# A change to a kernel

A Trainium2 kernel in raw Bass. Each change is traced through the code before it is run; then its result is given, and at the end why.

## The inputs

From the reference program:

~~~python
kernel_name = 'mk_perceiver_d1_seqx_r4_2d76fa'
~~~

The reference program's inputs, by name, type and shape:

~~~text
x: float32 [64, 32, 256]
ctx_1024: float32 [64, 257, 256]
L0_xattn_w_q: float32 [256, 1024]
L0_xattn_w_k: float32 [256, 1024]
L0_xattn_w_v: float32 [256, 1024]
L0_xattn_w_o: float32 [1024, 256]
L0_attn_Wq: float32 [256, 256]
L0_attn_Wk: float32 [256, 256]
L0_attn_Wv: float32 [256, 256]
L0_attn_Wo: float32 [256, 256]
L0_attn_bo: float32 [256]
L0_ffn_w_gate: float32 [704, 256]
L0_ffn_w_up: float32 [704, 256]
L0_ffn_w_down: float32 [256, 704]
~~~

## The kernel

This version passes the check below. Parts that the changes do not touch are left out, as marked.

~~~python
from collections import namedtuple
from contextlib import ExitStack, contextmanager
import concourse.bass as bass
from concourse import mybir
P = 128
ALU = mybir.AluOpType
ACT = mybir.ActivationFunctionType
F32 = mybir.dt.float32
U32 = mybir.dt.uint32
BF16 = mybir.dt.bfloat16
AX_X = mybir.AxisListType.X
LN_EPS = 1e-5
# ... lines 13 to 21 left out
class Chain:
    def __init__(self, eng, sem, per_tile):
        self.eng, self.sem, self.per_tile = eng, sem, per_tile
    def begin(self, tile):
        self.base, self.n = tile * self.per_tile, 0
    def __call__(self, ins):
# ... lines 28 to 30 left out
        self.eng.wait_ge(self.sem, self.base + self.n)
# ... lines 32 to 34 left out
    def sync(self):
        self.eng.wait_ge(self.sem, self.base + self.n)
    def end(self):
        assert self.n == self.per_tile, (self.n, self.per_tile)
def perceiver_layer(nc, x, ctx_1024, xw_q, xw_k, xw_v, xw_o, sw_q, sw_k, sw_v, sw_o, sb_o,
                    w_gate, w_up, w_down, out):
    B, SQ, D = x.shape
    SK = ctx_1024.shape[1]
    XI = xw_q.shape[1]
    F = w_gate.shape[0]
    H = 16
    XD, SD = XI // H, D // H
    N = B * SQ
    T = N // P
    BT = P // SQ
    KD = D // P
    XP = XI // P
    FC = -(-F // P)
    FR = F - (FC - 1) * P
    NB, FB = D // QBLK, F // QBLK
# ... lines 55 to 62 left out
    with ExitStack() as ctx:
        def sb(name, shape, dt=F32):
            return ctx.enter_context(nc.sbuf_tensor(name, shape, dt))
        def sem(name):
            return ctx.enter_context(nc.semaphore(name))
        banks = ctx.enter_context(nc.psum_tensor("bank", [P, 8, 512], F32))
        bank = [banks[:, i, :] for i in range(4)]
        bank2345, bank45, bank67 = banks[:, 2:6, :], banks[:, 4:6, :], banks[:, 6:8, :]
        x_dram = x.rearrange("b s d -> (b s) d").rearrange("(t p) d -> p t d", p=P)
        out_dram = out.rearrange("b s d -> (b s) d").rearrange("(t p) d -> p t d", p=P)
        y_scratch = nc.dram_tensor("y_scratch", (N, D), F32, kind="Internal").ap()
        ident = sb("ident", [P, P])
        xwq = sb("xwq", [P, KD, XI])
        xwk = sb("xwk", [P, KD, XI])
        xwv = sb("xwv", [P, KD, XI])
        xwo = sb("xwo", [P, XP, D])
        swq, swk, swv, swo = (sb(n, [P, KD, D]) for n in ("swq", "swk", "swv", "swo"))
        bo_rows = sb("bo_rows", [P, D])
        wgT = sb("wgT", [P, KD, F])
        wuT = sb("wuT", [P, KD, F])
        wdT = sb("wdT", [P, FC, D])
        neg_half = sb("neg_half", [P, T])
        key_mask = sb("key_mask", [P, SK])
        causal_rows = sb("causal_rows", [P, BT, SQ], BF16)
# ... lines 87 to 89 left out
        xall = sb("xall", [P, T, D])
# ... lines 91 to 94 left out
        WS = WB * QBLK
# ... lines 96 to 98 left out
        n_xn = sb("n_xn", [P, D])
        n_xnT = sb("n_xnT", [P, KD, P])
        a_qT = sb("a_qT", [P, KD, P])
        a_kb = sb("a_kblocks", [P, KD, BT, RH, SQ])
# ... lines 103 to 106 left out
        a_o = sb("a_o", [P, D])
        a_oT = sb("a_oT", [P, KD, P])
        a_res = sb("a_res", [P, D])
        f_stats, f_mv, f_ve, f_rstd = sb("f_stats", [P, 6]), sb("f_mv", [P, 2]), sb("f_ve", [P, 1]), \
            sb("f_rstd", [P, 1])
        f_xn = sb("f_xn", [P, D])
        f_grid_x = sb("f_grid_x", [P, D])
# ... lines 114 to 116 left out
        f_xq = sb("f_xq", [P, D])
# ... lines 118 to 121 left out
        f_out = sb("f_out", [P, D])
# ... lines 123 to 135 left out
        w_gate_at, w_up_at, w_down_at = 0, FC * D, 2 * FC * D
        SLAB = BT * SK * D // P
        wt_bank = (bank45[:, 0, :], bank45[:, 1, :], bank67[:, 0, :])
        groups = []
        for at, dst in ((w_gate_at, wgT), (w_up_at, wuT)):
            for k in range(KD):
                for c0, c1 in ((0, 4), (4, FC)):
                    n = min(c1 * P, F) - c0 * P
                    groups.append(([(at + c * D + k * P, P, min(P, F - c * P), (c - c0) * P)
                                    for c in range(c0, c1)], P, n, dst[:, k, c0 * P:c0 * P + n]))
        for c0 in range(0, FC, 2):
            for rows, cs in ((P, [c for c in (c0, c0 + 1) if F - c * P >= P]),
                             (FR, [c for c in (c0, c0 + 1) if F - c * P < P])):
                if cs:
                    groups.append(([(w_down_at + k * F + c * P, rows, P, (i * KD + k) * P)
                                    for i, c in enumerate(cs) for k in range(KD)], rows, len(cs) * D,
                                   wdT[0:rows, cs[0]:cs[-1] + 1, :].rearrange("p c d -> p (c d)")))
        ahead = {}
        def mark(eng):
            ahead[eng.engine] = eng.mark_branch_hint_location()
        @contextmanager
        def failed(eng):
            eng.wait_ge(s_known, 1)
            flag = eng.value_load(needs_all_keys[0:1, 0:1], min_val=0, max_val=1)
            name = f"all_keys_{eng.engine.value}"
            branch = eng.br_cond(flag, f"{name}_begin", f"{name}_end")
            branch.branch_hint(ahead[eng.engine])
            with nc.body(f"{name}_begin", valid_engines=bass.OrderedEngineSet([eng.engine])):
                yield
                eng.br(f"{name}_end")
# ... lines 166 to 183 left out
        def weight_slice(w_step, n):
            w_step.begin(n)
            cols = w_raw[:, bass.ds(n * WS, WS)]
            w_step(nc.vector.tensor_scalar(w_cur[:], cols, 1.0, None, ALU.mult))
# ... lines 188 to 190 left out
            round_blocks(nc, w_step, w_xn[:], w_pow[:], w_scale[:], WB,
                         cols.rearrange("p (n e) -> p n e", e=QBLK), s_wq)
            w_step.end()
        def turn_over(n, out):
            for _ in range(n):
                nc.tensor.matmul(out, ident[:], ident[:], start=True, stop=True)
        def cross_attention():
            with ExitStack() as st1:
                def psb(name, shape, dt=F32):
                    return st1.enter_context(nc.sbuf_tensor("x_" + name, shape, dt))
                NAT = 3
                c_first = psb("keys_in_rows", [P, NAT, D])
                crows = psb("first_keys", [P, KD, T - NAT, BT, SQ])
                call = psb("first_keysT", [P, KD, T - NAT, BT, SQ])
                stats, mv = psb("ln_stats", [P, T, 6]), psb("ln_mv", [P, T, 2])
                ve, rstd = psb("ln_ve", [P, T]), psb("ln_rstd", [P, T])
                xn = psb("xn", [P, D])
                xcT = psb("xcT", [P, 2 * KD, P])
                qT = psb("qT", [P, XP, P])
                kb = psb("k_blocks", [P, XP, BT, 2, SQ])
                v = psb("v", [P, XI])
                pr = psb("probs", [P, H, SQ])
                pm, psum_, pinv = psb("pmax", [P, H]), psb("psum", [P, H]), psb("pinv", [P, H])
                pT = psb("probsT", [P, H, SQ])
                oT = psb("oT", [P, XP, BT, SQ])
                slab = psb("ctx_slab", [P, SLAB])
                wk_abs = f_work[:].rearrange("p c f -> p (c f)")[:, 0:KD * XI].rearrange("p (k n) -> p k n", k=KD)
                ones = psb("ones", [P, 2])
                pair_rows = psb("pair_rows", [P, 2])
                q_red, q_top = psb("q_red", [P, XP]), psb("q_top", [P, XP])
                c_red = psb("c_red", [P, 1])
                tops = psb("tops", [P, 2])
                tops_all = psb("tops_all", [1, 2])
                reach = psb("reach", [P, XP])
                twice = psb("twice_bound", [1, 1])
                PARTS = ((0, 1), (1, 6), (6, T))
                NPARTS, KPARTS = ((0, 1), (1, NAT)), ((NAT, 6), (6, 11), (11, T))
                s_const, s_const_ready = sem("const_steps"), sem("const_ready")
                s_ident = sem("ident_ready")
                s_zeroed, s_blank = sem("pads_zeroed"), sem("k_blocks_zeroed")
                s_w = sem("ffn_weights_loaded")
# ... lines 232 to 243 stand in the diff
                s_o, s_oc = sem("out_ready"), sem("oT_ready")
                s_y, s_x1 = sem("y_projected"), sem("x1_ready")
                s_sl, s_slu, s_qu = sem("slab_loaded"), sem("slab_watched"), sem("queries_watched")
                s_d, s_dc = sem("softmax_steps"), sem("slab_steps")
                s_wabs, s_col = sem("wk_abs_ready"), sem("wk_columns_summed")
                s_colc = sem("column_sums_copied")
                s_reach, s_hb = sem("reach_ready"), sem("head_bound_ready")
                s_fin = sem("bound_steps")
                s_tops, s_topsall = sem("tops_ready"), sem("tops_turned")
                s_topsread = sem("tops_read")
# ... lines 254 to 259 stand in the diff
                        t0, t1 = PARTS[part]
                        sp.dma_start(xall[:, t0:t1, :], x_dram[:, t0:t1, :]).then_inc(s_x[part], 16)
                    def load_key_rows(part):
                        t0, t1 = NPARTS[part]
                        for f in range(BT):
                            sp.dma_start(c_first[f * SQ:(f + 1) * SQ, t0:t1, :],
                                         ctx_heads[f, 0:SQ, t0:t1, :]).then_inc(s_c0[part], 16)
                    def load_keys(part, n):
                        t0, t1 = KPARTS[part]
                        k, g = n // (P // 32), n % (P // 32)
                        at = k * P + g * 32
                        sp.dma_start(crows[g * 32:(g + 1) * 32, k, t0 - NAT:t1 - NAT, :, :],
                                     ctx_blocks[0:SQ, t0:t1, :, at:at + 32]).then_inc(s_c[part], 16)
                    def load_weight(dst, w, done):
                        sp.dma_start(dst[:], w.rearrange("(c p) n -> p c n", p=P)).then_inc(done, 16)
# ... lines 275 to 283 stand in the diff
                    load_weight(xwv, xw_v, s_vw)
                    load_weight(xwo, xw_o, s_ow)
                    load_slab(0)
                    load_rows(2)
                    sp.wait_ge(s_zeroed, 1)
                    for at, w in ((w_gate_at, w_gate), (w_up_at, w_up)):
                        dst = w_raw[:, at:at + FC * D].rearrange("p (c d) -> p c d", c=FC)
                        sp.dma_start(dst[:, 0:FC - 1, :],
                                     w[0:(FC - 1) * P, :].rearrange("(c p) d -> p c d", p=P)).then_inc(s_w, 16)
                        sp.dma_start(dst[0:FR, FC - 1, :], w[(FC - 1) * P:F, :]).then_inc(s_w, 16)
                    sp.dma_start(w_raw[:, w_down_at:w_down_at + KD * F].rearrange("p (c f) -> p c f", c=KD),
                                 w_down.rearrange("(c p) f -> p c f", p=P)).then_inc(s_w, 16)
# ... lines 296 to 309 left out
                def pool_program(pool, rest):
                    def masks():
                        nc.gpsimd.memset(ones[:], 1.0)
                        nc.gpsimd.memset(pair_rows[:], 0.0)
                        step(nc.gpsimd.memset(key_mask[:], 0.0))
                        for g in range(HG):
                            rows = slice(g * SQ, (g + 1) * SQ)
# ... lines 317 to 322 left out
                    def blanks():
# ... lines 324 to 326 left out
                        nc.gpsimd.memset(w_raw[FR:P, w_gate_at + (FC - 1) * D:w_gate_at + FC * D], 0.0)
                        nc.gpsimd.memset(w_raw[FR:P, w_up_at + (FC - 1) * D:w_up_at + FC * D], 0.0)\
# ... lines 329 to 336 left out
                        step(nc.gpsimd.affine_select(out=causal_rows[0:SQ], in_=causal_rows[0:SQ],
                                                     compare_op=ALU.is_ge, fill=NEG_HUGE, base=0,
                                                     pattern=[[0, BT], [1, SQ]], channel_multiplier=-1))
# ... lines 340 to 353 left out
                    step(nc.gpsimd.memset(ident[:], 0.0))
                    nc.gpsimd.affine_select(out=ident[:], in_=ident[:], compare_op=ALU.not_equal, fill=1.0,
                                            base=0, pattern=[[-1, P]], channel_multiplier=1).then_inc(s_ident, 1)
                    step(nc.gpsimd.memset(neg_half[:], -0.5))
                    for part, (t0, t1) in enumerate(PARTS):
                        pool.wait_ge(s_ve, part + 1)
                        nc.gpsimd.tensor_tensor(rstd[:, t0:t1], ve[:, t0:t1], neg_half[:, t0:t1],
                                                ALU.pow).then_inc(s_rstd, 1)
                        if part == 0:
                            masks()
                            blanks()
                    step.end()
                    roots(pool, 0)
# ... lines 367 to 380 stand in the diff
                        last.then_inc(s_t, 1)
                    def project_q(t):
                        if not (isinstance(t, int) and t == 0):
                            pe.wait_ge(s_x1, t)
                        for j in range(XP):
                            for k in range(KD):
                                last = nc.tensor.matmul(bank67[:, j // 4, (j % 4) * P:(j % 4 + 1) * P],
# ... lines 388 to 396 stand in the diff
                                                        start=(k == 0), stop=(k == KD - 1))
                        last.then_inc(s_k, 1)
                    def scores(t):
                        pe.wait_ge(s_qc, t + 1)
                        pe.wait_ge(s_kc, t + 1)
                        pe.wait_ge(s_kca, t + 1)
                        for j in range(XP):
                            for b in range(BT):
                                last = nc.tensor.matmul(bank[0][b * SQ:(b + 1) * SQ, j * 2 * SQ:(j + 1) * 2 * SQ],
                                                        qT[:, j, b * SQ:(b + 1) * SQ],
                                                        kb[:, j, b].rearrange("p h k -> p (h k)"),
                                                        start=True, stop=True, tile_position=(0, b * SQ))
                        last.then_inc(s_s, 1)
                    def project_v(t, last_o):
                        if last_o is not None:
                            pe.wait_ge(s_oc, last_o)
                        for half in range(2):
                            for k in range(KD):
                                last = nc.tensor.matmul(bank45[:, half, :], xcT[:, KD + k, :],
                                                        xwv[:, k, half * 512:(half + 1) * 512],
                                                        start=(k == 0), stop=(k == KD - 1))
                        last.then_inc(s_v, 1)
                    def weigh(t, spread):
# ... lines 420 to 424 left out
                        for h in range(H):
                            j, half = h // 2, (h % 2) * XD
                            for b in range(BT):
                                rows = slice(b * SQ, (b + 1) * SQ)
                                last = nc.tensor.matmul(bank2345[half:half + XD, b, j * SQ:(j + 1) * SQ],
                                                        v[rows, h * XD:(h + 1) * XD], pT[rows, h, :],
                                                        start=True, stop=True, tile_position=(b * SQ, half))
                        last.then_inc(s_o, 1)
                    def output(t):
                        pe.wait_ge(s_oc, t + 1)
                        for j in range(XP):
# ... lines 436 to 460 stand in the diff
                        project_q(t + 1)
                        weigh(t, t + 1)
                        scores(t + 1)
                        project_v(t + 1, t + 1)
                        turn(t + 2)
                        output(t)
                    tile_step(0)
                    with pe.Fori(1, T - 2) as t:
                        tile_step(t)
                    def turn_weights(n0, n1):
                        for n in range(n0, n1):
# ... lines 472 to 474 left out
                            for src, m, r, col in parts:
                                last = nc.tensor.transpose(wt_bank[n % len(wt_bank)][0:m, col:col + r],
                                                           w_raw[0:r, src:src + m], ident[0:r, 0:r])
                            last.then_inc(s_wt, 1)
                    project_k(T - 1)
# ... lines 480 to 488 left out
                    project_v(T - 1, T - 1)
                    rest.project_v(0, None)
# ... lines 491 to 499 left out
                    nc.tensor.matmul(bank45[0:XP, 0, 0:2], reach[:], pair_rows[:], start=True, stop=True)\
# ... lines 501 to 504 left out
                    rest.project_v(1, None)
                    rest.scores(1)
                    pe.wait_ge(s_tops, 1)
                    for i in range(2):
                        last = nc.tensor.transpose(bank45[0:1, 1, i * P:(i + 1) * P], tops[:, i:i + 1], ident[:])
                    last.then_inc(s_topsall, 1)
                    rest.output(0)
                    pe.wait_ge(s_wq, NS)
                    pe.wait_ge(s_topsread, 1)
                    pe.wait_ge(s_x1, T + 1)
                    turn_weights(0, 6)
                    rest.turn_xn(2)
                    rest.values(1)
                    rest.project_qk(2, 2)
                    turn_weights(6, len(groups))
                    rest.project_v(2, None)
                    rest.turn_o(1)
                def act_program(act, rest):
                    def turned(src):
# ... lines 524 to 530 stand in the diff
                    def copy_q(t):
                        act.wait_ge(s_q, t + 1)
                        act.wait_ge(s_qu, t + 1)
                        nc.scalar.copy(qT[:].rearrange("p (a j) n -> p a (j n)", a=2), bank67[:]).then_inc(s_qc, 1)
                    def exp(t):
                        act.wait_ge(s_sh, t + 1)
                        nc.scalar.activation(pr[:], pr[:], ACT.Exp).then_inc(s_e, 1)
                    def copy_v(t):
                        act.wait_ge(s_v, t + 1)
                        nc.scalar.copy(v[:].rearrange("p (a n) -> p a n", a=2), bank45[:]).then_inc(s_vc, 1)
                    def copy_o(t):
                        act.wait_ge(s_o, t + 1)
                        nc.scalar.copy(oT[:].rearrange("p j b q -> p b j q"),
                                       bank2345[:, :, 0:XP * SQ].rearrange("p b (j q) -> p b j q", q=SQ))\
                            .then_inc(s_oc, 1)
                    def copy_keys(t, parts):
                        act.wait_ge(s_cn, parts)
                        act.wait_ge(s_v, t)
                        nc.scalar.copy(xcT[:, KD:, :],
                                       call[:, :, bass.ds(t - NAT, 1)].rearrange("p k o b i -> p k (o b i)"))
                    def spread_k(t):
                        act.wait_ge(s_k, t + 1)
                        for i in range(2):
                            rows = slice(i * XD, (i + 1) * XD)
# ... lines 555 to 567 stand in the diff
                    exp(1)
                    copy_v(1)
                    copy_xc(2)
                    for part, (t0, t1) in enumerate(KPARTS):
                        with act.Fori(t0 - 2, t1 - 2) as t:
                            spread_k(t + 1)
                            copy_q(t + 1)
                            copy_o(t)
                            exp(t + 1)
                            copy_v(t + 1)
                            copy_keys(t + 2, part + 1)
                            copy_xc(t + 2)
                    def copy_weights(n0, n1):
                        for n in range(n0, n1):
                            parts, rows, width, dst = groups[n]
                            act.wait_ge(s_wt, n + 1)
                            nc.scalar.copy(dst, wt_bank[n % len(wt_bank)][0:rows, 0:width]).then_inc(s_wtc, 1)
# ... lines 585 to 591 left out
                    copy_v(T - 1)
                    act.wait_ge(s_clear, 3)
                    rest.copy_v(0)
# ... lines 595 to 600 left out
                    rest.copy_v(1)
# ... lines 602 to 609 left out
                    rest.copy_v(2)
                    rest.copy_oT(1)
                def dve_program(dve, rest):
# ... lines 613 to 617 left out
                    def spread_k(t):
                        dve.wait_ge(s_k, t + 1)
                        for i in range(2):
                            rows = slice(i * XD, (i + 1) * XD)
                            last = nc.vector.tensor_copy(kb[rows, 0:4, :, i, :].rearrange("p j b k -> p (j b) k"),
                                                         bank[2][rows, :].rearrange("p (n k) -> p n k", k=SQ))
                        last.then_inc(s_kc, 1)
                    def softmax_shift(t):
                        dve.wait_ge(s_s, t + 1)
                        step(nc.vector.scalar_tensor_tensor(
                            out=pr[:], in0=bank[0][:].rearrange("p (h k) -> p h k", h=H), scalar=XD ** -0.5,
                            in1=key_mask[:, 0:SQ].unsqueeze(1).to_broadcast([P, H, SQ]),
                            op0=ALU.mult, op1=ALU.add))
                        step(nc.vector.tensor_reduce(pm[:], pr[:], AX_X, ALU.max))
                        nc.vector.tensor_tensor(pr[:], pr[:], pm[:].unsqueeze(2).to_broadcast([P, H, SQ]),
                                                ALU.subtract).then_inc(s_sh, 1)
                    def watch_queries(t):
                        dve.wait_ge(s_qc, t + 1)
# ... lines 636 to 647 left out
                    def softmax_divide(t):
                        dve.wait_ge(s_e, t + 1)
                        step(nc.vector.tensor_reduce(psum_[:], pr[:], AX_X, ALU.add))
                        step(nc.vector.reciprocal(pinv[:], psum_[:]))
                        step(nc.vector.tensor_tensor(pr[:], pr[:], pinv[:].unsqueeze(2).to_broadcast([P, H, SQ]),
                                                     ALU.mult))
                    def turn_probs():
                        nc.vector.transpose(pT[:], pr[:]).then_inc(s_p, 1)
                    def add_residual(t):
                        dve.wait_ge(s_y, t + 1)
                        nc.vector.tensor_tensor(tile_of(xall, t), bank67[:, 0, 0:D], tile_of(xall, t),
# ... lines 659 to 663 left out
                    def turn_keys(part):
                        t0, t1 = KPARTS[part]
                        dve.wait_ge(s_c[part], 16 * KB)
                        for k in range(KD):
                            last = nc.vector.transpose(call[:, k, t0 - NAT:t1 - NAT].rearrange("p t b i -> p (t b i)"),
                                                       crows[:, k, t0 - NAT:t1 - NAT].rearrange("p t b i -> p (t b i)"))
# ... lines 670 to 693 left out
                            normalise(t + 2)
                        if residual:
                            take_stats(t - 1)
                        if spread:
                            spread_k(t + 1)
                        if slice_:
                            weight_slice(w_step, t - W0)
                        step.end()
                    start = Chain(dve, s_ln, 3 * len(PARTS))
                    step = Chain(dve, s_d, 2 + 1 + 3)
                    slab_step = Chain(dve, s_dc, 1)
# ... lines 705 to 717 stand in the diff
                    nc.vector.tensor_tensor(wk_abs[:, 0, :], wk_abs[:, 0, :], wk_abs[:, 1, :], ALU.add)\
                        .then_inc(s_wabs, 1)
# ... lines 720 to 726 stand in the diff
                    dve.wait_ge(s_const_ready, 2)
                    tile_step(0, False, False, True, True, False)
                    tile_step(1, True, True, True, True, False)
                    turn_keys(0)
                    row_statistics(2)
                    dve.wait_ge(s_rstd, 3)
                    start.end()
                    dve.wait_ge(s_w, 16 * 5)
                    for t0, t1 in ((W0, 5), (5, 10), (10, T - 2)):
                        with dve.Fori(t0, t1) as t:
                            tile_step(t, True, True, True, True, True)
                        if t1 < T - 2:
                            turn_keys(1 if t1 == 5 else 2)
                    n_step = Chain(dve, s_n, 2)
                    n_step.begin(0)
# ... lines 742 to 763 left out
                    fin(nc.vector.tensor_tensor(reach[:], reach[:], q_top[:], ALU.mult))
# ... lines 765 to 773 left out
                    fin(nc.vector.tensor_reduce(tops[0:XP, 1:2], bank45[0:XP, 0, 0:2], AX_X, ALU.max))
# ... lines 775 to 792 left out
        def all_keys():
            with ExitStack() as st1:
# ... lines 795 to 801 left out
                xn = psb("ln_xn", [P, 2, D])
# ... lines 803 to 811 left out
                rows_c = psb("ctx_rows", [P, KC, D])
                ctxT = psb("ctxT", [P, KD, SK])
                qz = psb("q_padded", [P, H, SQ])
                kT = psb("kT", [P, XP, SK])
                v = psb("v", [P, KC, XI])
# ... lines 817 to 821 left out
                oT = psb("oT", [P, XP, SQ])
                y = psb("y", [SQ, D])
# ... lines 824 to 827 left out
                s_qc = sem("g_q_ready")
# ... lines 829 to 844 left out
                NKV = XP + 2 * KC
                VH = XI // 2
# ... lines 847 to 868 left out
                def pe_program(pe):
                    for t in range(T):
# ... lines 871 to 873 left out
                        for k in range(KD):
                            last = nc.tensor.transpose(bank[t % 2][:, k * P:(k + 1) * P],
                                                       xn[:, t % 2, k * P:(k + 1) * P], ident[:])
# ... lines 877 to 879 left out
                    with pe.Fori(0, B) as b:
                        pe.wait_ge(s_cl, 32 * b + 32)
                        pe.wait_ge(s_kvc, b * NKV + 1)
                        for k in range(KD):
                            for c in range(KC):
                                m = crows(c)
                                last = nc.tensor.transpose(keys[:, k, c * P:c * P + m],
                                                           rows_c[0:m, c, k * P:(k + 1) * P], ident[0:m, 0:m])
                        last.then_inc(s_ct, 1)
                        for j in range(XP):
                            for k in range(KD):
                                last = nc.tensor.matmul(bank[0][:, j * SQ:(j + 1) * SQ],
# ... lines 892 to 896 left out
                        for n in range(NKV):
                            if n >= 2:
                                pe.wait_ge(s_kvc, b * NKV + n)
                            for k in range(KD):
                                if n < XP:
                                    last = nc.tensor.matmul(bank45[:, n % 2, 0:SK], xwk[:, k, n * P:(n + 1) * P],
                                                            ctxT[:, k, :], start=(k == 0), stop=(k == KD - 1))
                                else:
                                    c, half = divmod(n - XP, 2)
                                    m = crows(c)
                                    last = nc.tensor.matmul(bank45[0:m, n % 2, 0:VH],
                                                            ctxT[:, k, c * P:c * P + m],
                                                            xwv[:, k, half * VH:(half + 1) * VH],
                                                            start=(k == 0), stop=(k == KD - 1))
                            last.then_inc(s_kv, 1)
                        pe.wait_ge(s_qc, 2 * b + 2)
                        pe.wait_ge(s_kvc, (b + 1) * NKV + 1)
                        def scores(g):
                            for r in range(HG):
                                h = g * HG + r
                                last = nc.tensor.matmul(bank[1 + g % 2][r * SQ:(r + 1) * SQ, 0:SK], qz[:, h, :],
# ... lines 918 to 921 left out
                        for g in range(G):
# ... lines 923 to 925 left out
                            for c in range(KC):
                                m = crows(c)
                                last = nc.tensor.transpose(bank[3][0:m, c * P:(c + 1) * P],
                                                           sc[:, g % 2, c * P:c * P + m], ident[:])
                            last.then_inc(s_pt, 1)
                            pe.wait_ge(s_pc, b * G + g + 1)
                            for r in range(HG):
                                h = g * HG + r
                                half = (h % 2) * XD
                                for c in range(KC):
                                    m = crows(c)
                                    last = nc.tensor.matmul(
                                        bank67[half:half + XD, 0, (h // 2) * SQ:(h // 2 + 1) * SQ],
                                        v[0:m, c, h * XD:(h + 1) * XD], pT[0:m, g % 2, c, r * SQ:(r + 1) * SQ],
                                        start=(c == 0), stop=(c == KC - 1), tile_position=(0, half))
# ... lines 941 to 943 left out
                        for j in range(XP):
                            last = nc.tensor.matmul(bank67[0:SQ, 1, 0:D], oT[:, j, :], xwo[:, j, :],
                                                    start=(j == 0), stop=(j == XP - 1))
                        last.then_inc(s_y, 1)
                def act_program(act):
                    for t in range(T):
                        act.wait_ge(s_xt, t + 1)
                        nc.scalar.copy(xnT[:, :, t * P:(t + 1) * P],
                                       bank[t % 2][:, 0:KD * P].rearrange("p (k n) -> p k n", k=KD))\
# ... lines 953 to 955 left out
                    with act.Fori(0, B) as b:
                        act.wait_ge(s_ct, b + 2)
                        nc.scalar.copy(ctxT[:], keys[:, :, 0:SK]).then_inc(s_cc, 1)
                        for n in range(NKV):
                            act.wait_ge(s_kv, b * NKV + n + 1)
                            if n < XP:
                                nc.scalar.copy(kT[:, n, :], bank45[:, n % 2, 0:SK]).then_inc(s_kvc, 1)
                            else:
                                c, half = divmod(n - XP, 2)
                                m = crows(c)
                                nc.scalar.copy(v[0:m, c, half * VH:(half + 1) * VH],
                                               bank45[0:m, n % 2, 0:VH]).then_inc(s_kvc, 1)
                        for g in range(G):
# ... lines 969 to 973 left out
                            for c in range(KC):
                                m = crows(c)
                                last = nc.scalar.copy(pT[0:m, g % 2, c, :], bank[3][0:m, c * P:(c + 1) * P])
                            last.then_inc(s_pc, 1)
                        act.wait_ge(s_o, b + 1)
                        nc.scalar.copy(oT[:], bank67[:, 0, 0:XP * SQ].rearrange("p (j q) -> p j q", j=XP))\
# ... lines 980 to 982 left out
                        nc.scalar.copy(y[:], bank67[0:SQ, 1, 0:D]).then_inc(s_yc, 1)
                    act.wait_ge(s_n_shift, 3)
                def dve_program(dve):
# ... lines 986 to 1005 left out
                    with dve.Fori(0, B) as b:
                        step.begin(b)
                        dve.wait_ge(s_q, b + 1)
                        for half in range(2):
                            rows = slice(half * XD, (half + 1) * XD)
                            nc.vector.tensor_copy(
                                qz[rows, :, :].rearrange("p (j o) q -> p o j q", o=2)[:, half],
                                bank[0][rows, 0:XP * SQ].rearrange("p (j q) -> p j q", j=XP)).then_inc(s_qc, 1)
                        for g in range(G):
                            dve.wait_ge(s_s, b * G + g + 1)
                            step(nc.vector.scalar_tensor_tensor(out=sc[:, g % 2, :], in0=bank[1 + g % 2][:, 0:SK],
# ... lines 1017 to 1042 left out
        PeParts = namedtuple("PeParts", "scores turn_xn wait_xnT project_qk values project_v turn_o output steps last recount settle")
        ActParts = namedtuple("ActParts", "normalise_n copy_xn copy_qk copy_v exp grid_x copy_oT steps last recount")
        DveParts = namedtuple("DveParts", "begin take_max subtract_max turn_exp divide steps last settle")
        def layer():
# ... lines 1047 to 1069 left out
            def run_steps(eng, step, first, at):
                for t in range(first, 3):
                    step(at + t, True, t >= 0, t >= 1, t >= 2, False)
                with eng.Fori(at + 3, at + T - 1) as t:
                    step(t, True, True, True, True, True)
                for t in range(T - 1, T + 2):
                    if t == T + 1 and at == 0:
                        mark(eng)
# ... lines 1078 to 1082 left out
            h_bank = (bank[2], bank[0][:, 2 * P:])
            down_bank = bank45[:, 1, 2 * P:2 * P + D]
# ... lines 1085 to 1103 left out
            def pool_parts(pool, at):
# ... lines 1105 to 1107 left out
                def rescale_x(t):
                    pool.wait_ge(s_f_xr, t + 1)
                    if not (isinstance(t, int) and t == at):
# ... lines 1111 to 1129 left out
            def pe_parts(pe, at):
                def scores(t, first=2):
# ... lines 1132 to 1139 left out
                    for j in range(KD):
                        for b in range(BT):
                            for g in range(RG):
                                rows = slice(g * RR, (g + 1) * RR)
# ... lines 1144 to 1149 left out
                def turn_h(t, shifted, turned):
                    if shifted is not None:
                        pe.wait_ge(s_a_sh, shifted)
                    if turned is not None:
                        pe.wait_ge(s_n_xc, turned)
                    pe.wait_ge(s_f_hq, t + 1)
                    turn_hidden(s_f_ht)
                def turn_hidden(done):
                    for c in range(FC):
                        m = P if c < FC - 1 else FR
                        last = nc.tensor.transpose(h_bank[c // 4][0:m, (c % 4) * P:(c % 4 + 1) * P],
                                                   f_hq[:, c * P:c * P + m], ident[:])
# ... lines 1162 to 1164 left out
                def turn_xn(t, shifted=None):
# ... lines 1166 to 1168 left out
                    for k in range(KD):
                        last = nc.tensor.transpose(bank[0][:, k * P:(k + 1) * P], n_xn[:, k * P:(k + 1) * P],
                                                   ident[:])
# ... lines 1172 to 1183 left out
                def turn_xq(t, projected):
# ... lines 1185 to 1189 left out
                    for k in range(KD):
                        last = nc.tensor.transpose(bank67[:, 1, k * P:(k + 1) * P], f_xq[:, k * P:(k + 1) * P],
                                                   ident[:])
                    last.then_inc(s_f_xt, 1)
                def gate_up(t, added):
                    pe.wait_ge(s_f_xc, t + 1)
                    if isinstance(t, int) and t == at:
# ... lines 1197 to 1201 left out
                    for w, dst, done in ((wgT, bank45, s_f_g), (wuT, bank67, s_f_u)):
# ... lines 1203 to 1207 left out
                def values(t):
# ... lines 1209 to 1212 left out
                    for n, h in enumerate(heads_as_scored):
                        for b in range(BT):
                            rows = slice(b * SQ, (b + 1) * SQ)
                            last = nc.tensor.matmul(bank[1][rows, h * (SD + 1):(h + 1) * (SD + 1)],
# ... lines 1217 to 1219 left out
                def project_qk(t, shifted):
# ... lines 1221 to 1223 left out
                    for c, (w, j) in enumerate(((swq, 0), (swq, 1), (swk, 0), (swk, 1))):
                        for k in range(KD):
                            last = nc.tensor.matmul(bank[3][:, c * P:(c + 1) * P], w[:, k, j * P:(j + 1) * P],
                                                    n_xnT[:, k, :], start=(k == 0), stop=(k == KD - 1))
                    last.then_inc(s_a_qk, 1)
                def project_v(t, hidden):
                    if hidden is not None:
                        pe.wait_ge(s_f_h, hidden)
                    for k in range(KD):
                        last = nc.tensor.matmul(bank67[:, 1, D:2 * D], n_xnT[:, k, :], swv[:, k, :],
                                                start=(k == 0), stop=(k == KD - 1))
                    last.then_inc(s_a_v, 1)
                def turn_o(t):
                    pe.wait_ge(s_a_oc, t + 1)
                    for k in range(KD):
                        last = nc.tensor.transpose(bank[0][:, k * P:(k + 1) * P], a_o[:, k * P:(k + 1) * P],
                                                   ident[:])
                    last.then_inc(s_a_ot, 1)
                def output(t):
                    pe.wait_ge(s_a_otc, t + 1)
                    for k in range(KD):
                        last = nc.tensor.matmul(bank[1][:, 0:D], a_oT[:, k, :], swo[:, k, :],
                                                start=(k == 0), stop=(k == KD - 1))
                    last.then_inc(s_a_y, 1)
                def step(t, project, attend, norm, gate, down):
# ... lines 1249 to 1267 left out
                    if last_gate:
                        turn_over(11, bank[1][:, 0:P])
                    if project:
                        project_v(t + 1, t - 1 if gate else None)
# ... lines 1272 to 1275 left out
                def last():
                    pe.wait_ge(s_f_hq, T)
                    turn_hidden(s_l_ht)
                    turn_over(4, bank[1][:, 0:P])
# ... lines 1280 to 1288 left out
                return PeParts(scores, turn_xn, wait_xnT, project_qk, values, project_v, turn_o, output, steps, last, recount, settle)
            def act_parts(act, at):
                def shifts_for(t):
                    if at:
                        return 3
                    return 1 if isinstance(t, int) and t < 3 else 2
                def turned(src, n):
                    return src.rearrange("p (k n) -> p k n", n=P)[:, 0:n, :]
# ... lines 1297 to 1299 left out
                def copy_hidden(done):
                    nc.scalar.copy(f_hqT[0:FR, FC - 1, :], h_bank[1][0:FR, (FC - 5) * P:(FC - 4) * P])
                    if FC > 5:
                        nc.scalar.copy(f_hqT[:, 4:FC - 1, :], turned(h_bank[1], FC - 5))
                    nc.scalar.copy(f_hqT[:, 0:4, :], turned(h_bank[0][:, :], 4)).then_inc(done, 1)
                def normalise_n(t):
                    act.wait_ge(s_n_shift, shifts_for(t))
                    if not (isinstance(t, int) and t == at):
# ... lines 1308 to 1311 left out
                def copy_xn(t):
                    act.wait_ge(s_n_xt, t + 1)
                    nc.scalar.copy(n_xnT[:], turned(bank[0][:, :], KD)).then_inc(s_n_xc, 1)
# ... lines 1315 to 1317 left out
                def copy_xq(t):
                    act.wait_ge(s_f_xt, t + 1)
                    nc.scalar.copy(f_xqT[:], turned(bank67[:, 1, :], KD)).then_inc(s_f_xc, 1)
# ... lines 1321 to 1329 left out
                def copy_qk(t):
                    act.wait_ge(s_a_qk, t + 1)
                    nc.scalar.mul(a_qT[:], turned(bank[3][:, :], KD), D ** -0.5).then_inc(s_a_qc, 1)
                    for i in range(RH):
                        last = nc.scalar.activation(
                            a_kb[:, :, :, i, :], bank[3][:, KD * P:].rearrange("p (j b k) -> p j b k", j=KD, b=BT),
                            ACT.Copy, scale=turn_rows[:, i:i + 1])
                    last.then_inc(s_a_kb, 1)
                def copy_v(t):
                    act.wait_ge(s_a_v, t + 1)
                    nc.scalar.copy(a_v[:, :, 0:SD], bank67[:, 1, D:2 * D].rearrange("p (h d) -> p h d", h=H))\
                        .then_inc(s_a_vc, 1)
                def copy_oT(t):
                    act.wait_ge(s_a_ot, t + 1)
                    nc.scalar.copy(a_oT[:], turned(bank[0][:, :], KD)).then_inc(s_a_otc, 1)
                def step(t, project, attend, norm, gate, down):
# ... lines 1346 to 1365 left out
                    if project:
                        copy_v(t + 1)
# ... lines 1368 to 1376 left out
                return ActParts(normalise_n, copy_xn, copy_qk, copy_v, exp, grid_x, copy_oT, steps, last, recount)
            def dve_parts(dve, at):
# ... lines 1379 to 1404 left out
                def divide(t):
                    dve.wait_ge(s_a_o, t + 1)
                    heads = bank[1][:, 0:H * (SD + 1)].rearrange("p (h d) -> p h d", h=H)
# ... lines 1408 to 1412 left out
                def step(t, project, attend, norm, gate, down):
# ... lines 1414 to 1416 left out
                    if norm:
# ... lines 1418 to 1420 left out
                        x_step.later(nc.vector.tensor_tensor(tile_of(t - 1), bank[1][:, 0:D], a_res[:], ALU.add))
# ... lines 1422 to 1450 left out
                    if gate:
                        f_step.sync()
                        dve.wait_ge(s_f_u, t - 1)
                        f_step.later(nc.vector.scalar_tensor_tensor(
                            out=f_h, in0=f_h, scalar=0.5,
                            in1=bank67[:].rearrange("p a n -> p (a n)")[:, 0:F], op0=ALU.mult, op1=ALU.mult))
# ... lines 1457 to 1503 left out
        with nc.Block() as block:
            @block.sync
            def _(sp):
# ... lines 1507 to 1518 left out
            def _(pool):
# ... lines 1520 to 1526 left out
            def _(pe):
# ... lines 1528 to 1538 left out
            def _(act):
# ... lines 1540 to 1549 left out
            def _(dve):
# ... lines 1551 to 1621 left out
~~~

## The check

Each version is built for the chip and then run in the instruction-level simulator with its race detector on. The run must end, and the outputs must be finite and agree with the reference within bounds. A version can fail by a data race, a semaphore race, a deadlock, NaN or inf, wrong values, a read of memory that it has not written, or a refusal by the build. The simulator fills memory that was never written with NaN and refuses most reads of bytes that still belong to an earlier tile.

## Change 1, to the kernel above

~~~diff
--- before.py
+++ after.py
@@ -232,12 +232,15 @@
                 s_x = [sem(f"x_part{i}_loaded") for i in range(len(PARTS))]
                 s_c = [sem(f"keys_part{i}_loaded") for i in range(len(KPARTS))]
                 s_c0 = [sem(f"key_rows_part{i}_loaded") for i in range(len(NPARTS))]
-                s_qw, s_kw, s_vw, s_ow = sem("wq_loaded"), sem("wk_loaded"), sem("wv_loaded"), sem("wo_loaded")
+                s_qw, s_vw, s_ow = sem("wq_loaded"), sem("wv_loaded"), sem("wo_loaded")
+                s_kw = [sem(f"wk_half{i}_loaded") for i in range(2)]
                 s_ln, s_ve, s_rstd = sem("ln_steps"), sem("ln_var_ready"), sem("ln_rstd_ready")
                 s_xn = sem("xn_ready")
                 s_t, s_tc = sem("xc_turned"), sem("xcT_ready")
                 s_q, s_qc = sem("q_projected"), sem("qT_ready")
                 s_cn = sem("keys_turned")
+                s_t0, s_tc0 = sem("first_key_rows_turned"), sem("first_key_rowsT_ready")
+                s_warm = sem("blank_ready")
                 s_k, s_kc, s_kca = sem("k_projected"), sem("k_blocks_dve_ready"), sem("k_blocks_act_ready")
                 s_v, s_vc = sem("v_projected"), sem("v_ready")
                 s_s, s_sh, s_e, s_p = sem("scores"), sem("shifted"), sem("exp_ready"), sem("probsT_ready")
@@ -254,6 +257,14 @@
                 ctx_heads = ctx_1024.rearrange("(t f) s d -> f s t d", f=BT)
                 ctx_blocks = ctx_1024.rearrange("(t f) s d -> s t f d", f=BT)
                 KB = KD * P // 32
+                WH = XI // 2
+                def load_wk(eng, half):
+                    cols = slice(half * WH, (half + 1) * WH)
+                    eng.dma_start(xwk[:, :, cols], xw_k[:, cols].rearrange("(c p) n -> p c n", p=P))\
+                        .then_inc(s_kw[half], 16)
+                def load_first_keys(eng, f):
+                    eng.dma_start(c_first[f * SQ:(f + 1) * SQ, 0:1, :],
+                                  ctx_heads[f, 0:SQ, 0:1, :]).then_inc(s_c0[0], 16)
                 ctx_slabs = ctx_1024.rearrange("b s d -> (b s d)").rearrange("(t p n) -> p t n", t=T, p=P)
                 def sp_program(sp):
                     def load_rows(part):
@@ -275,9 +286,10 @@
                     def load_slab(t):
                         sp.dma_start(slab[:], ctx_slabs[:, bass.ds(t, 1), :].rearrange("p o n -> p (o n)"))\
                             .then_inc(s_sl, 16)
+                    for f in range(BT // 2):
+                        load_first_keys(sp, f)
                     load_rows(0)
-                    load_key_rows(0)
-                    load_weight(xwk, xw_k, s_kw)
+                    load_wk(sp, 1)
                     load_weight(xwq, xw_q, s_qw)
                     load_rows(1)
                     load_key_rows(1)
@@ -367,14 +379,15 @@
                     pool.wait_ge(s_load, 16 * 5)
                     rest.residual(0)
                     roots(pool, 1)
+                blank = pr[:].rearrange("p h k -> p (h k)")[:, 0:P]
                 def pe_program(pe, rest):
                     def turn(t):
                         pe.wait_ge(s_xn, t + 1)
                         for k in range(KD):
                             last = nc.tensor.transpose(bank[1][:, k * P:(k + 1) * P], xn[:, k * P:(k + 1) * P],
                                                        ident[:])
-                        if isinstance(t, int) and t < NAT:
-                            pe.wait_ge(s_c0[0 if t == 0 else 1], 16 * BT)
+                        if isinstance(t, int) and 0 < t < NAT:
+                            pe.wait_ge(s_c0[1], 16 * BT)
                             for k in range(KD):
                                 last = nc.tensor.transpose(bank[1][:, (KD + k) * P:(KD + k + 1) * P],
                                                            c_first[:, t, k * P:(k + 1) * P], ident[:])
@@ -388,9 +401,20 @@
                                                         xwq[:, k, j * P:(j + 1) * P], xcT[:, k, :],
                                                         start=(k == 0), stop=(k == KD - 1))
                         last.then_inc(s_q, 1)
+                    def turn_first_keys():
+                        pe.wait_ge(s_c0[0], 16 * BT)
+                        for k in range(KD):
+                            last = nc.tensor.transpose(bank[0][:, k * P:(k + 1) * P],
+                                                       c_first[:, 0, k * P:(k + 1) * P], ident[:])
+                        last.then_inc(s_t0, 1)
                     def project_k(t):
-                        pe.wait_ge(s_tc, t + 1)
+                        if isinstance(t, int) and t == 0:
+                            pe.wait_ge(s_tc0, 1)
+                        else:
+                            pe.wait_ge(s_tc, t + 1)
                         for j in range(XP):
+                            if isinstance(t, int) and t == 0 and j % 4 == 0:
+                                pe.wait_ge(s_kw[j // 4], 16)
                             for k in range(KD):
                                 last = nc.tensor.matmul(bank[2 + j // 4][:, (j % 4) * P:(j % 4 + 1) * P],
                                                         xwk[:, k, j * P:(j + 1) * P], xcT[:, KD + k, :],
@@ -436,25 +460,30 @@
                             last = nc.tensor.matmul(bank67[:, 0, 0:D], oT[:, j].rearrange("p b q -> p (b q)"),
                                                     xwo[:, j, :], start=(j == 0), stop=(j == XP - 1))
                         last.then_inc(s_y, 1)
+                    pe.wait_ge(s_warm, 1)
+                    for _ in range(4):
+                        nc.tensor.matmul(bank[2][:, 0:P], blank, blank, start=True, stop=True)
                     pe.wait_ge(s_ident, 1)
-                    turn_over(9, bank[2][:, 0:P])
+                    turn_over(5, bank[2][:, 0:P])
+                    turn_first_keys()
+                    turn_over(3, bank[2][:, 0:P])
+                    project_k(0)
                     turn(0)
-                    turn_over(5, bank[2][:, 0:P])
-                    pe.wait_ge(s_kw, 16)
-                    project_k(0)
                     pe.wait_ge(s_qw, 16)
+                    pe.wait_ge(s_tc, 1)
                     project_q(0)
+                    pe.wait_ge(s_vw, 16)
+                    project_v(0, None)
+                    turn(1)
                     pe.wait_ge(s_const_ready, 1)
                     pe.wait_ge(s_wabs, 2)
+                    pe.wait_ge(s_qc, 1)
                     for j in range(XP):
-                        last = nc.tensor.matmul(bank[1][:, j:j + 1], wk_abs[:, 0, j * P:(j + 1) * P], ones[:, 0:1],
+                        last = nc.tensor.matmul(bank67[:, 0, j:j + 1], wk_abs[:, 0, j * P:(j + 1) * P], ones[:, 0:1],
                                                 start=True, stop=True)
                     last.then_inc(s_col, 1)
                     scores(0)
-                    pe.wait_ge(s_vw, 16)
-                    project_v(0, None)
                     pe.wait_ge(s_colc, 1)
-                    turn(1)
                     pe.wait_ge(s_ow, 16)
                     def tile_step(t):
                         project_k(t + 1)
@@ -524,7 +553,7 @@
                         return src.rearrange("p (k n) -> p k n", n=P)
                     def copy_xc(t):
                         act.wait_ge(s_t, t + 1)
-                        if isinstance(t, int) and t < NAT:
+                        if isinstance(t, int) and 0 < t < NAT:
                             nc.scalar.copy(xcT[:], turned(bank[1][:])).then_inc(s_tc, 1)
                         else:
                             nc.scalar.copy(xcT[:, 0:KD, :], turned(bank[1][:, 0:D])).then_inc(s_tc, 1)
@@ -555,13 +584,18 @@
                             last = nc.scalar.copy(kb[rows, 4:8, :, i, :].rearrange("p j b k -> p (j b) k"),
                                                   bank[3][rows, :].rearrange("p (n k) -> p n k", k=SQ))
                         last.then_inc(s_kca, 1)
+                    load_wk(act, 0)
+                    for f in range(BT // 2, BT):
+                        load_first_keys(act, f)
+                    act.wait_ge(s_t0, 1)
+                    nc.scalar.copy(xcT[:, KD:, :], turned(bank[0][:, 0:D])).then_inc(s_tc0, 1)
                     copy_xc(0)
                     act.wait_ge(s_blank, 1)
                     spread_k(0)
                     copy_q(0)
+                    copy_v(0)
+                    copy_xc(1)
                     exp(0)
-                    copy_xc(1)
-                    copy_v(0)
                     spread_k(1)
                     copy_q(1)
                     copy_o(0)
@@ -705,13 +739,15 @@
                     w_step = Chain(dve, s_dw, 9)
                     dve.sem_inc(s_x1, 1)
                     dve.sem_inc(s_qu, 1)
+                    nc.vector.memset(blank, 0.0).then_inc(s_warm, 1)
                     nc.vector.memset(kb[:], 0.0).then_inc(s_blank, 1)
                     nc.vector.memset(q_top[:], 0.0)
                     start.begin(0)
                     row_statistics(0)
                     dve.wait_ge(s_rstd, 1)
                     normalise(0)
-                    dve.wait_ge(s_kw, 16)
+                    for half in range(2):
+                        dve.wait_ge(s_kw[half], 16)
                     nc.vector.tensor_scalar(wk_abs.bitcast(U32), xwk[:].bitcast(U32), 0x7FFFFFFF, None,
                                             ALU.bitwise_and).then_inc(s_wabs, 1)
                     dve.wait_ge(s_wabs, 1)
@@ -720,7 +756,7 @@
                     spread_k(0)
                     row_statistics(1)
                     dve.wait_ge(s_col, 1)
-                    nc.vector.tensor_copy(reach[:], bank[1][:, 0:XP]).then_inc(s_colc, 1)
+                    nc.vector.tensor_copy(reach[:], bank67[:, 0, 0:XP]).then_inc(s_colc, 1)
                     dve.wait_ge(s_rstd, 2)
                     dve.wait_ge(s_t, 1)
                     normalise(1)
~~~

### Trace

1. Hunks in the diff's order.
 - Semaphores: `s_kw` becomes a list of two; `s_t0`, `s_tc0`, `s_warm` are new.
 - Helpers `load_wk` (one column half of `xwk`) and `load_first_keys` (one 32-row block of `c_first[:, 0:1]`).
 - SP program: half the first key rows, `load_rows(0)`, `load_wk(sp, 1)`.
 - PE helper: `blank`, a view of `pr`; `turn(t)` uses the key branch only for `0 < t < NAT`.
 - PE: new `turn_first_keys` into `bank[0]`; `project_k(0)` waits on `s_tc0` and each `s_kw[j // 4]`.
 - PE prologue: blank matmuls, reordered; `project_v(0, None)` and `turn(1)` now precede the column-sum matmuls, which move from `bank[1]` to `bank67`.
 - ACT: `copy_xc` condition; two DMA groups; a copy into `xcT[:, KD:, :]`; `copy_v(0)` and `copy_xc(1)` ahead of `exp(0)`.
 - DVE: memset of `blank`, two `s_kw` waits, `reach` read from `bank67`.

2. Shapes. `BT = P // SQ`, and `nc.vector.transpose(pT[:], pr[:])` with the 32-wide blocks in the key loads is consistent with SQ = 32 and BT = 4. `XP` must be 8, since banks 2 and 3 take `j // 4` in 0..1, so XI = 1024 and WH = 512. `load_wk(act, 0)` writes columns 0:512, `load_wk(sp, 1)` 512:1024; disjoint. `project_k(0)` waits `s_kw[0]` at j = 0 and `s_kw[1]` at j = 4; column block j = 3 ends at 512. The split agrees with the waits.

3. Are the split key loads counted fully? SP sends f = 0, 1 and ACT sends f = 2, 3, each adding 16 to `s_c0[0]`, 64 in all. The only printed wait is `pe.wait_ge(s_c0[0], 16 * BT)` = 64. The Trainium skill warns that partial counts say nothing when DMAs share a semaphore, but 64 is the total of all four, so every byte has landed. `c_first` rows 0:128 of slot 0 are complete.

4. The blank matmuls. `pr` is [P, 16, 32], flattened to 512 columns, so 0:P is in range. `nc.vector.memset(blank, 0.0).then_inc(s_warm, 1)` writes it, and `pe.wait_ge(s_warm, 1)` precedes the reads. The next writer of `pr` is `softmax_shift(0)`, after `s_s` reaches 1, which PE raises in `scores(0)`, later in its program. MATMULs complete in program order per the Trainium skill, so the reads are done. Output goes to `bank[2]`, which PE alone uses until `project_k(0)` is done and signals `s_k`. Closed.

5. `turn_first_keys`: it reads `ident` after `s_ident` and writes `bank[0]`, with no earlier printed user. ACT waits `s_t0` 1 and copies `bank[0][:, 0:D]` into `xcT[:, KD:, :]`, raising `s_tc0`. `project_k(0)` waits `s_tc0` 1. The following `turn_over(3, bank[2][:, 0:P])` is in a different bank from the ACT read. `scores(0)` overwrites `bank[0]` only after `s_tc0` was seen. Closed.

6. `turn(0)` waits `s_xn` 1, writes only `bank[1][:, 0:KD*P]`, raises `s_t` to 1. ACT `copy_xc(0)` takes the else branch, fills `xcT[:, 0:KD]`, raises `s_tc` to 1. PE waits `s_tc` 1 before `project_q(0)`. `project_v(0, None)` reads `xcT[:, KD:]`, established by the earlier `s_tc0` wait. These proceed.

7. Next on PE is `turn(1)`. Its first line is `pe.wait_ge(s_xn, t + 1)`, so `s_xn` must be 2. Who raises it the second time? The body of `normalise` is left out. `turn(0)` waits for 1 and `turn(1)` for 2, with one `xn` buffer and the DVE waiting `s_t` 1 before `normalise(1)`, so the second value belongs to `normalise(1)`. An earlier rise to 2 would let `turn(1)` read `xn` before tile 1 is in it.

8. Where does DVE reach `normalise(1)`? The printed order after the change is:
 `spread_k(0)`, `row_statistics(1)`, `dve.wait_ge(s_col, 1)`, `nc.vector.tensor_copy(reach[:], bank67[:, 0, 0:XP]).then_inc(s_colc, 1)`, `dve.wait_ge(s_rstd, 2)`, `dve.wait_ge(s_t, 1)`, `normalise(1)`.
 So DVE must see `s_col` = 1 first. The hunk edits the `reach` copy's source bank but leaves this order.

9. Who raises `s_col`? The printed increment is `last.then_inc(s_col, 1)` after the eight `wk_abs` matmuls on PE. In the old text those matmuls preceded `scores(0)`, `project_v(0, None)`, `pe.wait_ge(s_colc, 1)` and only then `turn(1)`. In the new text `turn(1)` stands before `pe.wait_ge(s_const_ready, 1)` and the matmuls. PE therefore sits in `turn(1)` with `s_xn` = 1, never reaching the `s_col` increment.

10. Can the cycle be broken by another engine? DVE waits `s_col` at 0; PE waits `s_xn` at 1. An engine's own instruction stream runs past neither wait. ACT does `spread_k(0)`, `copy_q(0)`, `copy_v(0)`, then `copy_xc(1)` waits `s_t` 2, which comes from `turn(1)`; it stalls too. The three initial `sem_inc`-style seeds shown are for `s_x1` and `s_qu`, not `s_col` or `s_xn`. Correction: two seeds are printed, not three; the conclusion stands.

11. Remaining places. Column sums in `bank67[:, 0, 0:8]` are written after `s_qc` 1, so ACT's `copy_q(0)` has read the queries; this is never reached anyway. The loop's next `bank67` writes follow `s_colc`. `xcT` for tile 1: ACT would overwrite it in `copy_xc(1)` after `copy_v(0)` saw `s_v` 1, so `project_v(0)` is finished, and `project_q(0)` precedes it on PE. No race arises there. SBUF does not grow: `blank` is a view, and four extra semaphores net are needed; the full count cannot be formed.

12. Forecast: the accesses up to the stall are ordered by the waits in steps 3 to 6. PE waits in `turn(1)` for `normalise(1)`, while DVE waits before `normalise(1)` for the column sums that PE issues after `turn(1)`. This cycle holds on every schedule, so the run should stop in a deadlock during the cross-attention prologue.

Verdict before the run: it deadlocks (chance of passing: 3 in 100).

### Result

The version deadlocked.

~~~text
DeadlockException: Deadlock detected!
simulate(): machine quiescent with 20 timeline(s) still parked — deadlock:
  core 0 I-284: parked on SemWait { wait: SyncWait { sync_type: semaphore, id: 132, ant_name: Some("ln_var_ready"), wait_mode: sem_ge_imm, wait_value: Some(3), wait_reg: None }, receive_overhead_ns: 35 }
  core 0 I-2914: parked on SemWait { wait: SyncWait { sync_type: semaphore, id: 135, ant_name: Some("xc_turned"), wait_mode: sem_ge_imm, wait_value: Some(2), wait_reg: None }, receive_overhead_ns: 8 }
  core 0 I-3631: parked on SemWait { wait: SyncWait { sync_type: semaphore, id: 162, ant_name: Some("wk_columns_summed"), wait_mode: sem_ge_imm, wait_value: Some(1), wait_reg: None }, receive_overhead_ns: 7 }
  core 0 I-476: parked on SemWait { wait: SyncWait { sync_type: semaphore, id: 134, ant_name: Some("xn_ready"), wait_mode: sem_ge_imm, wait_value: Some(2), wait_reg: None }, receive_overhead_ns: 29 }
[cut]
~~~

## Trying a fix

Steps 7 to 10 found it: PE I-476 needs `xn_ready` 2 from `normalise(1)`, while DVE I-3631 waits earlier for `wk_columns_summed` 1. I-2914 (`xc_turned` 2) follows; I-284 (`ln_var_ready` 3) likely does too. Only the DVE order needs mending, which keeps `turn(1)` early.

~~~diff
--- before.py
+++ after.py
@@ -756,9 +756,9 @@
                     spread_k(0)
                     row_statistics(1)
-                    dve.wait_ge(s_col, 1)
-                    nc.vector.tensor_copy(reach[:], bank67[:, 0, 0:XP]).then_inc(s_colc, 1)
                     dve.wait_ge(s_rstd, 2)
                     dve.wait_ge(s_t, 1)
                     normalise(1)
+                    dve.wait_ge(s_col, 1)
+                    nc.vector.tensor_copy(reach[:], bank67[:, 0, 0:XP]).then_inc(s_colc, 1)
                     dve.wait_ge(s_const_ready, 2)
                     tile_step(0, False, False, True, True, False)
~~~

`normalise(1)` then needs only `s_rstd` 2 and `s_t` 1, so `turn(1)` can run and PE reaches the column sums. `s_colc` still holds back `project_q(1)`, the next writer of `bank67`. No count or space changes. The risk is a wait in a left-out body, or a race in the reordered prologue that the deadlock hid; the printed buffers show none, so a pass is likely. Chance of passing: 88 in 100.

The patched version passed the check.

The run confirms that moving the two DVE lines cures the deadlock and that nothing it hid fails the check; the patched version was not run on a chip. The `reach` copy can no longer precede `normalise(1)`. Moving the PE's `turn(1)` below the column sums would also break the cycle, but takes back part of the change. The forecast's "needs only `s_rstd` 2 and `s_t` 1" covers the printed waits; the body of `normalise` is left out.

## Why change 1 failed

The rule comes from the code: two in-order programs must not each wait for an increment that the other issues behind its own wait. Before the change the PE issued the column sums ahead of `turn(1)`, so the same DVE order was safe. A chip would hang too (not run); the Trainium skill ("Debugging Trainium Hangs") lists an unsatisfiable set of semaphore waits as a cause.

The trace in hindsight. The forecast was right, for the right cause; steps 7 to 9 decided it and hold.

Step 10 contains one false count, "three initial `sem_inc`-style seeds"; two are printed, `s_x1` and `s_qu`, as that step itself then states. The net of four semaphores in step 11 recounts correctly.

Step 7 inferred the second `s_xn` increment from the waits, since the body of `normalise` is left out. The park on `xn_ready` 2, and the patched version, which moves only the DVE wait and the copy and passes, bear it out. The ACT stall in step 10 is matched by `xc_turned` 2. No run showed a second fault.

To carry over. When a block is moved earlier in one engine's program past a semaphore increment, check that whatever the block waits for is not itself issued, on another engine, behind a wait for that increment.
